# A change to a kernel

A Trainium2 kernel in Tile for eight cores. Each change is traced through the code before it is run; then its result is given, and at the end why.

## The inputs

From the reference program:

~~~python
kernel_name = 'mk_macaron_d1_jaxref_r8_d39879'
~~~

The reference program's inputs, by name, type and shape, before any split over the cores:

~~~text
L0_attn_x: bfloat16 [16, 256, 128]
L0_attn_Wq: bfloat16 [128, 128]
L0_attn_bq: bfloat16 [128]
L0_attn_Wk: bfloat16 [128, 128]
L0_attn_bk: bfloat16 [128]
L0_attn_Wv: bfloat16 [128, 128]
L0_attn_bv: bfloat16 [128]
L0_attn_Wo: bfloat16 [128, 128]
L0_attn_bo: bfloat16 [128]
L0_ffn_wqkv: bfloat16 [2, 128, 1536]
L0_ffn_q_scale: bfloat16 [2, 64]
L0_ffn_k_scale: bfloat16 [2, 64]
L0_ffn_wo: bfloat16 [2, 512, 128]
L0_ffn_ln_g: bfloat16 [2, 128]
L0_ffn_ln_b: bfloat16 [2, 128]
L0_ffn_w1: bfloat16 [2, 128, 682]
L0_ffn_b1: bfloat16 [2, 682]
L0_ffn_w2: bfloat16 [2, 341, 128]
L0_ffn_b2: bfloat16 [2, 128]
~~~

## The kernel

This version passes the check below.

~~~python
import numpy as np
import ml_dtypes
import concourse.bass as bass
import concourse.tile as tile
from concourse import mybir
F32 = mybir.dt.float32
BF = mybir.dt.bfloat16
A = mybir.ActivationFunctionType
O = mybir.AluOpType
NCORE = 8
T = 256
HC = (114, 114, 113)
HO = (0, 114, 228)
HID = 341
def input_shard_spec():
    return {"L0_attn_x": (("core_a", "core_b", "hbm"), None, None)}
def _consts():
    bf = ml_dtypes.bfloat16
    p = np.arange(128)
    ident = np.eye(128, dtype=np.float32)
    cmat = ident - 1.0 / 128
    ones = np.full((128, 128), 1.0 / 128, np.float32)
    sel = (p[:, None] // 32 == p[None, :] // 32).astype(np.float32)
    i32 = (p[:, None] % 32 == np.arange(32)[None, :]).astype(np.float32)
    mk = np.zeros((128, 8, 128), np.float32)
    for s in range(8):
        q = 32 * s + p % 32
        k0 = 0 if s < 4 else (64 if s < 6 else 128)
        key = k0 + np.arange(128)
        ok = (key[None, :] <= q[:, None]) & (q[:, None] <= key[None, :] + 64)
        mk[:, s, :] = np.where(ok, 0.0, -1e30)
    c0 = np.concatenate([ident, cmat, ones], 1).astype(bf)
    drop = ident.copy()
    drop[127, :] = -1.0
    drop[:, 127] = 0.0
    e127 = np.zeros((128, 128), np.float32)
    e127[:, 127] = 1.0
    c1 = np.concatenate([sel, i32, drop, e127, mk.reshape(128, -1)], 1).astype(bf)
    half = np.arange(0, 64, 2, dtype=np.float64)
    inv = 1.0 / 10000.0 ** (half / 64)
    t = np.arange(T, dtype=np.float64)
    fr = inv[:, None] * t[None, :]
    base = (half + 0.4 * 64) / (1.4 * 64)
    sc = base[:, None] ** ((t[None, :] - T // 2) / 32.0)
    tabs = []
    for s in (sc * 8.0, 1.0 / sc):
        for tr in (np.cos(fr), np.sin(fr)):
            tabs.append(np.tile(tr * s, (4, 1)))
    tab = np.stack(tabs, 1).reshape(128, 4, 2, 128).transpose(0, 2, 1, 3).astype(bf)
    km = np.zeros((128, 4), np.float32)
    km[p, (p // 8) % 4] = 1.0
    return c0, c1, tab, km
class View:
    def __init__(self, vt, chain=()):
        self.vt, self.chain = vt, chain
    def _add(self, *step):
        return View(self.vt, self.chain + (step,))
    def __getitem__(self, i):
        return self._add("get", i)
    def rearrange(self, p, **kw):
        return self._add("rearrange", p, kw)
    def unsqueeze(self, d):
        return self._add("unsqueeze", d)
    def to_broadcast(self, sh):
        return self._add("to_broadcast", sh)
    def real(self):
        a = self.vt.tile
        for s in self.chain:
            if s[0] == "get":
                a = a[s[1]]
            elif s[0] == "rearrange":
                a = a.rearrange(s[1], **s[2])
            else:
                a = getattr(a, s[0])(s[1])
        return a
class VT(View):
    def __init__(self, tile_=None, psum=None, avail=0.0):
        self.vt, self.chain = self, ()
        self.tile, self.psum, self.avail = tile_, psum, avail
        self.writers, self.readers = [], []
        self.users = 0
        self.bank = None
def _real(a):
    return a.real() if isinstance(a, View) else a
class Op:
    def __init__(self, alts, reads, writes, tset, stream):
        self.alts, self.reads, self.writes, self.tset, self.stream = alts, reads, writes, tset, stream
        self.preds, self.succs = {}, []
        self.prio = 0.0
LAT = {("PE", "PE"): 0, ("DVE", "DVE"): 110, ("ACT", "ACT"): 150, ("POOL", "POOL"): 60}
def lat(a, b):
    if a == "SP":
        return 2000
    return LAT.get((a, b), 210 if a == "PE" else 160)
class Recorder:
    def __init__(self, nc, psum_pool):
        self.nc, self.pool = nc, psum_pool
        self.ops, self.stream = [], 0
    def psum(self, dt=F32):
        return VT(psum=dt)
    def emit(self, alts, out, ins, tset=None, after=()):
        outs_ = {o.vt for o in out}
        ins_ = {i.vt for i in ins if isinstance(i, View)}
        op = Op(alts, ins_, outs_, tset, self.stream)
        for p in after:
            op.preds[p] = True
        for t in ins_:
            for w in t.writers:
                if w is not op:
                    op.preds[w] = True
        for t in outs_:
            if t.readers or t in ins_:
                for p in t.readers + t.writers:
                    if p is not op:
                        op.preds[p] = True
                t.writers, t.readers = [], []
            elif t.psum is not None and t.writers:
                op.preds[t.writers[-1]] = True
        for t in ins_:
            t.readers.append(op)
        for t in outs_:
            t.writers.append(op)
        for t in ins_ | outs_:
            t.users += 1
        self.ops.append(op)
        return op
    def schedule(self, seed=0, noise=0.0, win=30.0, pen=0.0, bankw=0.0):
        rng = np.random.default_rng(seed)
        ops = self.ops
        pos = {o: i for i, o in enumerate(ops)}
        for o in ops:
            for p in o.preds:
                p.succs.append(o)
        for o in reversed(ops):
            best = 0.0
            for s in o.succs:
                best = max(best, s.prio + lat(o.alts[0][0], s.alts[0][0]))
            o.prio = best + min(a[1] for a in o.alts)
        for o in ops:
            o.prio += noise * rng.standard_normal()
        left = {o: len(o.preds) for o in ops}
        fin = {}
        eng = {"PE": 0.0, "ACT": 0.0, "DVE": 0.0, "POOL": 1500.0, "SP": 10500.0}
        banks = [0.0] * 8
        cur = EXP
        ready = [o for o in ops if not left[o]]
        order = []
        while ready:
            cands = []
            nfree = sum(b is not None for b in banks)
            bank_t = sorted(b for b in banks if b is not None)
            for o in ready:
                need = sum(1 for t in o.writes if t.psum is not None and t.bank is None)
                if need > nfree:
                    continue
                base = max([0.0] + [t.avail for t in o.reads])
                if need:
                    base = max(base, bank_t[need - 1])
                opts = []
                sw_ = {}
                for a in o.alts:
                    e = a[0]
                    rt = base
                    for p in o.preds:
                        rt = max(rt, fin[p][1] + lat(fin[p][0], e))
                    sw = 1283.0 if (e == "ACT" and o.tset and o.tset != cur) else 0.0
                    sw_[e] = sw
                    st = max(rt, eng[e] + sw)
                    opts.append((st + a[1], max(rt, eng[e]), st, a))
                f, key, st, a = min(opts, key=lambda z: z[0])
                cands.append((key + (pen if sw_[a[0]] else 0.0), st, f, o, a))
            assert cands, "PSUM deadlock"
            k0 = min(c[0] for c in cands)
            e0 = min(cands, key=lambda c: (c[0], -(c[3].prio - c[3].stream)))[4][0]
            cc = [c for c in cands if c[4][0] == e0 and c[0] <= k0 + win]
            key, st, f, o, a = max(cc, key=lambda c: (c[3].prio - c[3].stream, -pos[c[3]]))
            need = [t for t in o.writes if t.psum is not None and t.bank is None]
            for t in need:
                i = min((i for i in range(8) if banks[i] is not None), key=lambda i: banks[i])
                t.bank = i
                banks[i] = None
            e = a[0]
            if e == "ACT" and o.tset:
                cur = o.tset
            eng[e] = f if e != "SP" else st + 60
            fin[o] = (e, f)
            order.append((st, f, o, a))
            for t in o.reads | o.writes:
                t.users -= 1
                if t.psum is not None and t.users == 0:
                    banks[t.bank] = f + 160
            ready.remove(o)
            for s in o.succs:
                left[s] -= 1
                if not left[s]:
                    ready.append(s)
        assert len(order) == len(ops)
        return order
    def issue(self, order):
        cur = EXP
        for st, f, o, a in order:
            for t in o.writes:
                if t.psum is not None and t.tile is None:
                    t.tile = self.pool.tile([128, 512], t.psum, name=f"bk{t.bank}", tag=f"bk{t.bank}")
            if a[0] == "ACT" and o.tset and o.tset != cur:
                cur = o.tset
                self.nc.scalar.preload_act_table_set(cur)
            a[2]()
EXP = "natural_log_exp_and_others"
GELU = "gelu_and_others"
PECOL = 0.6
UWP = 2150
OFF00, OFF10, OFF01, OFF11 = 0.0, 500.0, 3000.0, 3500.0
PAIRS = ((0, 1),)
def kernel(tc, ins, outs):
    nc = tc.nc
    V, S, G, PE = nc.vector, nc.scalar, nc.gpsimd, nc.tensor
    X = {k.replace("L0_", ""): v[tuple(slice(None) for _ in v.shape)] for k, v in ins.items()}
    out = outs[0]
    c0, c1, tab, km = _consts()
    d_c0 = nc.inline_tensor(c0, name="c_c0")
    d_c1 = nc.inline_tensor(c1, name="c_c1")
    d_tab = nc.inline_tensor(tab, name="c_tab")
    d_km = nc.inline_tensor(km, name="c_km")
    import contextlib
    with contextlib.ExitStack() as st:
        cp = st.enter_context(tc.sbuf_pool(name="const", bufs=1))
        pB = st.enter_context(tc.psum_pool(name="pB", bufs=1))
        E_ = mybir.EngineType
        st.enter_context(tc.manual_schedule())
        R = Recorder(nc, pB)
        named = {}
        def sb(shape, dt, name, avail=0.0):
            if name not in named:
                named[name] = VT(cp.tile(shape, dt, name=name), avail=avail)
                named[name].nm = name
            return named[name]
        xin = sb([128, 2, 2, 128], BF, "xin", 2600)
        C0 = sb([128, 384], BF, "c0", 3000)
        C1 = sb([128, 416], BF, "c1", 4100)
        mk = sb([128, 8, 128], BF, "mk", 6100)
        scr = sb([4, 64], BF, "scr", 3600)
        rows = sb([7, 128], BF, "rows", 8000)
        wq0 = [sb([128, 1024], BF, f"wqkr{l}", 3800 + 6000 * l) for l in range(2)]
        wv0 = [sb([128, 512], BF, f"wv{l}", 5300 + 4800 * l) for l in range(2)]
        tabc = sb([128, 2, 4, 128], BF, "tabc", 4900)
        b1r = sb([1, 2, 682], BF, "b1r", 8000)
        wo = [sb([128, 4, 128], BF, f"wo{l}", 7000 + 4000 * l) for l in range(2)]
        w1r = [sb([128, 682], BF, f"w1r{l}", 8500 + 3000 * l) for l in range(2)]
        w2 = [sb([128, 3, 128], BF, f"w2{l}", 9200 + 3000 * l) for l in range(2)]
        aw = sb([128, 4, 128], BF, "aw", 13000)
        kmt = sb([128, 4], F32, "kmt", 13500)
        def ld(o, i, e=nc.sync):
            e.dma_start(out=_real(o), in_=i)
        ld(xin.rearrange("p b n c -> p b (n c)"), X["attn_x"].rearrange("b (p n) c -> p b (n c)", n=2))
        ld(C0[:], d_c0[:, :], nc.scalar)
        for i, n in enumerate("qk"):
            ld(scr[2 * i : 2 * i + 2, :], X[f"ffn_{n}_scale"], nc.scalar)
        ld(wq0[0][:], X["ffn_wqkv"][0, :, 0:1024])
        ld(C1[:], d_c1[:, 0:416], nc.scalar)
        ld(tabc[:], d_tab[:, :, :, :])
        ld(wv0[0][:], X["ffn_wqkv"][0, :, 1024:1536])
        ld(mk[:], d_c1[:, 416:].rearrange("p (s k) -> p s k", s=8))
        for l in range(2):
            if l:
                ld(wq0[l][:], X["ffn_wqkv"][l, :, 0:1024])
                ld(wv0[l][:], X["ffn_wqkv"][l, :, 1024:1536])
            ld(wo[l][:], X["ffn_wo"][l].rearrange("(c p) d -> p c d", p=128))
            if not l:
                ld(rows[0:2, :], X["ffn_ln_g"])
                ld(rows[2:4, :], X["ffn_ln_b"])
                ld(b1r[:], X["ffn_b1"].unsqueeze(0))
                ld(rows[4:5, :], X["attn_bq"].unsqueeze(0))
                ld(rows[5:6, :], X["attn_bo"].unsqueeze(0))
                ld(rows[6:7, :], X["attn_bv"].unsqueeze(0))
            ld(w1r[l][:], X["ffn_w1"][l])
            ld(w2[l][0:114, 0:2, :], X["ffn_w2"][l, 0:228, :].rearrange("(c p) d -> p c d", p=114))
            ld(w2[l][0:113, 2, :], X["ffn_w2"][l, 228:341, :])
            ld(w2[l][113:114, 2, :], X["ffn_b2"][l : l + 1, :])
        for i, n in enumerate(("Wq", "Wk", "Wv", "Wo")):
            ld(aw[:, i, :], X["attn_" + n])
        ld(kmt[:], d_km[:, :])
        ident, cmat, ones = C0[:, 0:128], C0[:, 128:256], C0[:, 256:384]
        sel, i32, drop, e127 = C1[:, 0:128], C1[:, 128:160], C1[:, 160:288], C1[0:1, 288:416]
        OFF = {(0, 0): OFF00, (1, 0): OFF10, (0, 1): OFF01, (1, 1): OFF11}
        CH = [(b, h) for h in range(2) for b in range(2)]
        epsT = sb([128, 1], F32, "eps")
        V.memset(epsT.real(), 1e-5)
        vaug = [[sb([128, 8, 65], BF, f"v{b}{n}") for n in range(3)] for b in range(2)]
        av = [[sb([128, 16, 9], BF, f"av{b}{n}") for n in range(2)] for b in range(2)]
        for b in range(2):
            for n in range(3):
                G.memset(vaug[b][n][:, :, 64:65].real(), 1.0)
            for n in range(2):
                G.memset(av[b][n][:, :, 8:9].real(), 1.0)
        hsT, oTs, gas, xs, xbs, kq, rls, hns = {}, {}, {}, {}, {}, {}, {}, {}
        for b, h in CH:
            k = f"{b}{h}"
            hsT[b, h] = [sb([128, 129], BF, f"hs{k}{n}") for n in range(2)]
            if h == 0:
                V.memset(hsT[b, h][0][64:128, 0:1].real(), 0.0)
            V.memset(hsT[b, h][0][0:64, 128:129].real(), 0.0)
            oTs[b, h] = sb([128, 4, 130], BF, f"oT{k}")
            gas[b, h] = sb([128, 3, 130], BF, f"ga{k}")
            V.memset(gas[b, h][:, 2, :].real(), 1.0)
            for t_ in (oTs[b, h], gas[b, h]):
                if h == 0:
                    V.memset(t_[:, :, 0:1].real(), 0.0)
                V.memset(t_[:, :, 129:130].real(), 0.0)
            xs[b, h] = sb([128, 128], F32, f"x{k}")
            xbs[b, h] = sb([128, 128], BF, f"xb{k}")
            kq[b, h] = [sb([128, 2, 2, 128 + 64 * h], BF, f"qk{k}{u}") for u in range(2)]
            hns[b, h] = sb([128, 128], BF, f"hg{k}")
            V.memset(hns[b, h][96:128, :].real(), 1.0)
            rls[b, h] = sb([128, 48], F32, f"rl{k}")
        cols = sb([128, 7], F32, "cols")
        colb = sb([128, 7], BF, "colb")
        csc = sb([128, 2, 4], F32, "csc")
        screp = sb([4, 2, 4, 32], BF, "screp")
        w1 = [sb([128, 682], BF, f"w1{l}") for l in range(2)]
        wqk = [[sb([128, 2, 128], BF, f"wqk{l}{u}") for u in range(4)] for l in range(2)]
        tabs = {(l, h): sb([128, 2, 2, 2, 128], BF, f"tab{l}{h}") for l in range(2) for h in range(2)}
        bop = sb([128, 1], F32, "bop")
        idf = sb([128, 128], F32, "idf")
        def d1(n):
            return 1.042 * n + 65
        def d2(n):
            return 0.521 * n + 65
        def act(o, i, f, n, tset=None, **kw):
            ns = 0.833 * n + 51 + (93 if any(isinstance(v, View) for v in kw.values()) else 0)
            def fn():
                S.activation(_real(o), _real(i), f, **{k: _real(v) for k, v in kw.items()})
            R.emit([("ACT", ns, fn)], [o], [i] + list(kw.values()), tset)
        def tt(o, a, b, op, ns, pool=None, sq=None):
            alts = [("DVE", ns, lambda: V.tensor_tensor(_real(o), _real(a), _real(b), op=op))]
            if pool:
                alts.append(("POOL", pool, lambda: G.tensor_tensor(_real(o), _real(a), _real(b), op=op)))
            if sq:
                alts.append(("ACT", sq, lambda: S.activation(_real(o), _real(a), A.Square)))
            return R.emit(alts, [o], [a, b])
        def ts(o, a, s1, s2, ns, pool=None, **kw):
            alts = [("DVE", ns, lambda: V.tensor_scalar(_real(o), _real(a), _real(s1), _real(s2), **kw))]
            if pool:
                alts.append(("POOL", pool, lambda: G.tensor_scalar(_real(o), _real(a), _real(s1), _real(s2), **kw)))
            R.emit(alts, [o], [a, s1, s2])
        def stt(o, a, s, b, ns, **kw):
            R.emit([("DVE", ns, lambda: V.scalar_tensor_tensor(_real(o), _real(a), _real(s), _real(b), **kw))], [o], [a, s, b])
        def copy(o, i, act_n=None, dve=None, pool=None):
            alts = []
            if act_n:
                alts.append(("ACT", 0.833 * act_n + 51, lambda: S.activation(_real(o), _real(i), A.Copy)))
            if dve:
                alts.append(("DVE", dve, lambda: V.tensor_copy(_real(o), _real(i))))
            if pool:
                alts.append(("POOL", pool, lambda: G.tensor_copy(_real(o), _real(i))))
            R.emit(alts, [o], [i])
        def mm(o, l, r, n, start=True, stop=True, **kw):
            return (o, [l, r], n, lambda: PE.matmul(_real(o), _real(l), _real(r), start=start, stop=stop, **kw))
        def tr(o, i, n, k=None):
            id_ = ident if k is None else ident[0:k, 0:k]
            return (o, [i, ident], n, lambda: PE.transpose(_real(o), _real(i), id_.real()))
        def pe(calls, conc=1, after=()):
            ns = sum(max(c[2], 32) for c in calls) * PECOL / conc
            def fn():
                for c in calls:
                    c[3]()
            return R.emit([("PE", ns, fn)], [c[0] for c in calls], [v for c in calls for v in c[1]], after=after)
        def setup_wqk(l):
            for u in (0, 2, 1, 3):
                copy(
                    wqk[l][u].rearrange("p j (h d) -> p j h d", h=4),
                    wq0[l][:, 256 * u : 256 * u + 256].rearrange("p (h j d) -> p j h d", h=4, j=2),
                    dve=130,
                    pool=330,
                )
        def setup_scales():
            copy(screp[:].rearrange("p j r d -> p r j d"), scr[:].rearrange("p (j d) -> p j d", j=2).unsqueeze(1).to_broadcast([4, 4, 2, 32]), dve=130)
            pt = R.psum(BF)
            pe([tr(pt[:, 4 * j : 4 * j + 4], screp[:, j].rearrange("p r d -> p (r d)"), 4, 4) for j in range(2)])
            copy(csc[:].rearrange("p j i -> p (j i)"), pt[:, 0:8], dve=75)
        def setup_cols():
            pt = R.psum(BF)
            pe([tr(pt[:, 0:7], rows[:, :], 7, 7)])
            copy(cols[:], pt[:, 0:7], dve=75)
            copy(colb[:], pt[:, 0:7], dve=75)
        def setup_tab(l, h):
            t_ = tabs[l, h]
            for i in range(2):
                ca = csc[:, 0, 2 * i + l : 2 * i + l + 1]
                cb = csc[:, 1, 2 * i + l : 2 * i + l + 1]
                ts(t_[:, i, :, 0, :], tabc[:, h, 2 * i : 2 * i + 2, :], ca, None, 140, pool=620, op0=O.mult)
                ts(t_[:, i, 0, 1, :], tabc[:, h, 2 * i, :], cb, None, 110, pool=600, op0=O.mult)
                ts(t_[:, i, 1, 1, :], tabc[:, h, 2 * i + 1, :], cb, -1.0, 110, pool=600, op0=O.mult, op1=O.mult)
        def setup_w1(l):
            dl = sb([128, 128], BF, f"dl{l}")
            ts(dl[:], drop, cols[:, l : l + 1], None, 110, op0=O.mult)
            copy(dl[:, 127:128], colb[:, 2 + l : 3 + l], dve=70)
            for o in (0, HID):
                pb = R.psum()
                pe([
                    mm(pb[:, 0:HID], dl[:], w1r[l][:, o : o + HID], HID, True, False),
                    mm(pb[:, 0:HID], e127, b1r[0:1, l, o : o + HID], HID, False, True),
                ])
                copy(w1[l][:, o : o + HID], pb[:, 0:HID], dve=d1(HID), act_n=HID)
        def setup_attn():
            pb = R.psum()
            pe([mm(pb[:, 0:1], aw[:, 3, :], colb[:, 6:7], 64)])
            tt(bop[:], pb[:, 0:1], cols[:, 5:6], O.add, 75)
        def norm(k, xb):
            pc = R.psum()
            xc = pc[:, 0:128]
            pe([mm(xc, cmat, xb, 128)])
            sq = sb([128, 128], BF, f"nsq{k}")
            act(sq[:], xc, A.Square, 128)
            pv = R.psum()
            pe([mm(pv[:, 0:128], ones, sq[:], 128)])
            lv = sb([128, 128], F32, f"nlv{k}")
            act(lv[:], pv[:, 0:128], A.Ln, 128, EXP, bias=epsT[:])
            rs = sb([128, 128], F32, f"nrs{k}")
            act(rs[:], lv[:], A.Exp, 178, EXP, scale=-0.5)
            return xc, rs
        def shifted(pw, l_, rhs):
            cs = []
            n = len(l_)
            for i, (w, r) in enumerate(zip(l_, rhs)):
                cs.append(mm(pw[0:64, 0:129], w[:, 0:64], r[:, 1:130], 80, i == 0, i == n - 1))
                cs.append(mm(pw[64:128, 0:129], w[:, 64:128], r[:, 0:129], 80, i == 0, i == n - 1))
            return cs
        def ffn_attention(b, h, l, li):
            R.stream = OFF[b, h]
            k = f"{b}{h}"
            hs, hs2 = hsT[b, h]
            vs = vaug[b]
            tts = []
            pss = R.psum()
            for u in range(2):
                pp = R.psum()
                ppv = pp[:].rearrange("p (i j t) -> p i j t", i=2, j=2)
                pe([mm(ppv[:, i, j, :], wqk[l][u + 2 * i][:, j, :], hs[:, 0:128], 128) for i in range(2) for j in range(2)])
                q = sb([128, 2, 2, 128], BF, f"q{k}{u}")
                copy(q[:], ppv, act_n=512, dve=598)
                sq = sb([128, 2, 2, 128], BF, f"sq{k}{u}")
                tt(sq[:], q[:], q[:], O.mult, d2(512), pool=1105, sq=520)
                po_ = pss[:, T * u : T * u + T].rearrange("p (i t) -> p i t", i=2)
                pe([mm(po_, sel, sq[:, :, j, :], T, j == 0, j == 1) for j in range(2)])
                uw = sb([128, 2, 2, 2, 128], BF, f"uw{k}{u}")
                tt(uw[:], q[:].unsqueeze(2).to_broadcast([128, 2, 2, 2, 128]), tabs[l, h][:], O.mult, 600, pool=UWP)
                t_ = sb([128, 2, 2, 128], BF, f"tt{k}{u}")
                tt(t_[:], uw[:, :, 0], uw[:, :, 1, ::-1, :], O.add, d2(512), pool=1105)
                tts.append(t_)
            lr = sb([128, 2, 2, 128], F32, f"lr{k}")
            act(lr[:].rearrange("p u i t -> p (u i t)"), pss[:], A.Ln, 512, EXP)
            r0 = sb([128, 2, 2, 128], BF, f"r0{k}")
            act(r0[:], lr[:], A.Exp, 562, EXP, scale=-0.5)
            r = sb([128, 2, 2, 128], BF, f"r{k}")
            ts(r[:], r0[:], 1e12, None, 200, op0=O.min)
            pp = R.psum()
            pe([mm(pp[:], hs[:, 0:128], wv0[l][:], 512)])
            copy(vs[h][:, :, 0:64], pp[:].rearrange("p (h d) -> p h d", h=8), act_n=512, dve=598)
            o_, i_ = (vs[2][0:64], vs[0][64:128]) if h == 0 else (vs[2][64:128], vs[1][0:64])
            R.emit([("SP", 200, lambda: nc.sync.dma_start(out=_real(o_), in_=_real(i_)))], [o_], [i_])
            kt = kq[b, h]
            k0 = 64 * h
            aft = []
            for u in range(2):
                aft.append(tt(kt[u][:, :, :, k0 : k0 + 128], tts[u][:], r[:, u].unsqueeze(2).to_broadcast([128, 2, 2, 128]), O.mult, d2(512), pool=1105))
                if h == 0:
                    copy(kq[b, 1][u][:, 1, :, 0:64], kt[u][:, 1, :, 64:128], pool=200)
            pb = [R.psum() for _ in range(4)]
            pv = [p_[:, 0:T].rearrange("p (u q) -> p u q", u=2) for p_ in pb]
            cs = []
            for s in range(4):
                for g in range(4):
                    rr = slice(32 * g, 32 * g + 32)
                    cs.append(mm(pv[g][:, :, 32 * s : 32 * s + 32], mk[rr, 4 * h + s, :], i32[rr, :].unsqueeze(1).to_broadcast([32, 2, 32]), 64,
                                 s == 0, False, tile_position=(32 * g, 0)))
            pe(cs, conc=4, after=aft[:1])
            blocks = ((0, 0, 128),) if h == 0 else ((0, 0, 64), (64, 64, 128))
            for u in range(2):
                cs = []
                for c, q0, q1 in blocks:
                    for j in range(2):
                        for g in range(4):
                            rr = slice(32 * g, 32 * g + 32)
                            cs.append(mm(pv[g][:, u, q0:q1], kt[u][rr, 1, j, c : c + 128], kt[u][rr, 0, j, k0 + q0 : k0 + q1], max(q1 - q0, 100),
                                         False, u == 1 and j == 1 and q1 == 128, tile_position=(32 * g, 0)))
                pe(cs, conc=3.5)
            Ps = []
            for g in range(4):
                P = sb([128, 2, 128], BF, f"P{k}{g}")
                act(P[:], pv[g], A.Exp, T, EXP)
                Ps.append(P)
            on = [sb([128, 4, 64], BF, f"on{k}{u}") for u in range(2)]
            pt = R.psum(BF)
            for u in range(2):
                po = R.psum()
                pov = po[:, 0:260].rearrange("p (i d) -> p i d", i=4)
                cs = []
                for g in range(4):
                    hd = 4 * u + g
                    if h == 0:
                        cs.append(mm(pov[:, g, :], Ps[g][:, u, :], vs[0][:, hd, :], 80))
                    else:
                        cs.append(mm(pov[0:64, g, :], Ps[g][:, u, 0:64], vs[2][:, hd, :], 60))
                        cs.append(mm(pov[64:128, g, :], Ps[g][:, u, 64:128], vs[1][:, hd, :], 60))
                pe(cs)
                c_ = 8 * li + 4 * u
                sl = rls[b, h][:, c_ : c_ + 4]
                R.emit([("DVE", 560, lambda u=u, pov=pov, sl=sl: (
                    V.reciprocal(_real(sl), _real(pov[:, :, 64])),
                    V.tensor_tensor(_real(on[u][:]), _real(pov[:, :, 0:64]),
                                    _real(sl.unsqueeze(2).to_broadcast([128, 4, 64])), op=O.mult)))], [on[u], rlk[b, h]], [pov])
                pe([tr(pt[:, 256 * u + 128 * c : 256 * u + 128 * c + 128], on[u][:, 2 * c : 2 * c + 2, :].rearrange("p e d -> p (e d)"), 128) for c in range(2)])
            oT = oTs[b, h]
            copy(oT[:, :, 1:129], pt[:, 0:512].rearrange("p (c t) -> p c t", c=4), act_n=512, dve=598)
            if h == 0:
                copy(oTs[b, 1][:, :, 0:1], oT[:, :, 128:129], pool=90)
            pw = R.psum()
            cs = shifted(pw, [wo[l][:, c, :] for c in range(4)], [oT[:, c] for c in range(4)])
            pe(cs)
            tt(hs2[:], hs[:], pw[:, 0:129], O.add, d1(129))
        mine = [sb([64, 2, 2, 128], BF, f"mine{h}") for h in range(2)]
        every = [cp.tile([64, 8, 512], BF, name=f"every{h}") for h in range(2)]
        rlk = {c: VT() for c in CH}
        def ffn_in(b, h, l):
            R.stream = OFF[b, h]
            k = f"{b}{h}"
            hs2 = hsT[b, h][1]
            xc, rs = norm(k, hs2[:, 0:128])
            hn = hns[b, h]
            tt(hn[0:127, :], xc[0:127], rs[0:127, :], O.mult, d1(128))
            pgs = []
            for cc in ((0, 1), (2,)):
                pg = R.psum()
                n = HC[cc[0]]
                m = len(cc)
                cs = []
                for i, o in enumerate([HID + HO[c] for c in cc] + [HO[c] for c in cc]):
                    cs.append(mm(pg[0:n, 128 * i : 128 * i + 128], w1[l][:, o : o + n], hn[:], 128))
                pe(cs)
                pgs.append(pg)
            return pgs
        def ffn_gelu(bs, h, pgs):
            R.stream = OFF[bs[-1], h]
            gls = {b: sb([128, 3, 128], BF, f"gl{b}{h}") for b in bs}
            def fn():
                for b in bs:
                    p0, p1 = pgs[b]
                    S.activation(_real(gls[b][0:114, 0:2, :].rearrange("p c t -> p (c t)")), _real(p0[0:114, 0:256]), A.Gelu)
                    S.activation(_real(gls[b][0:113, 2, :]), _real(p1[0:113, 0:128]), A.Gelu)
            R.emit([("ACT", len(bs) * 422, fn)], list(gls.values()), [p_ for b in bs for p_ in pgs[b]], GELU)
            return gls
        def ffn_out(b, h, l, pgs, gl, last=False):
            R.stream = OFF[b, h]
            hs, hs2 = hsT[b, h]
            ga = gas[b, h]
            x, xb = xs[b, h], xbs[b, h]
            if l:
                stt(x[0:64, :], hs2[0:64, 0:128], 0.5, x[0:64, :], d1(128), op0=O.mult, op1=O.add)
                stt(x[64:128, :], hs2[64:128, 1:129], 0.5, x[64:128, :], d1(128), op0=O.mult, op1=O.add)
            if last:
                xt = sb([64, 2, 128], F32, f"xt{b}{h}")
                px = R.psum()
                xv = x[:].rearrange("c (p n) -> c n p", n=2)
                pe([mm(px[0:64, 128 * n : 128 * n + 128], xv[:, n, :], idf[:], 512, is_transpose=True) for n in range(2)])
                copy(xt[:].rearrange("p n c -> p (n c)"), px[0:64, 0:T], act_n=T, dve=d1(T))
            tt(ga[0:114, 0:2, 1:129], pgs[0][0:114, 256:512].rearrange("p (c t) -> p c t", c=2), gl[0:114, 0:2, :], O.mult, d1(256))
            tt(ga[0:113, 2, 1:129], pgs[1][0:113, 128:256], gl[0:113, 2, :], O.mult, d1(128))
            pw = R.psum()
            K = 114
            if last:
                gv = [ga[0:K, c, 1:129].rearrange("k (p n) -> k n p", n=2) for c in range(3)]
                pe([mm(pw[0:64, 128 * n : 128 * n + 128], gv[c][:, n, :], w2[l][0:K, c, :], 128, c == 0, c == 2) for n in range(2) for c in range(3)])
                stt(mine[h][:, b].rearrange("p n c -> p (n c)"), pw[0:64, 0:T], 0.5, xt[:].rearrange("p n c -> p (n c)"), d1(T), op0=O.mult, op1=O.add)
            elif l:
                pe([mm(pw[:, 0:128], w2[l][0:K, c, :], ga[0:K, c, 1:129], 128, c == 0, c == 2) for c in range(3)])
                stt(xb[:], pw[:, 0:128], 0.5, x[:], d1(128), op0=O.mult, op1=O.add)
                stt(x[:], pw[:, 0:128], 0.5, x[:], d1(128), op0=O.mult, op1=O.add)
            else:
                if h == 0:
                    copy(gas[b, 1][0:114, :, 0:1], ga[0:114, :, 128:129], pool=90)
                pe(shifted(pw, [w2[l][0:K, c, :] for c in range(3)], [ga[0:K, c] for c in range(3)]))
                tt(hs[:], hs2[:], pw[:, 0:129], O.add, d1(129))
        def ffn_start(b, h):
            R.stream = OFF[b, h]
            xc, rs = norm(f"{b}{h}", xbs[b, h][:])
            hs = hsT[b, h][0]
            tt(hs[0:64, 0:128], xc[0:64], rs[0:64, :], O.mult, d1(128))
            tt(hs[64:128, 1:129], xc[64:128], rs[64:128, :], O.mult, d1(128))
            if h == 0:
                copy(hsT[b, 1][0][64:128, 0:1], hs[64:128, 128:129], pool=90)
        def ffn(f):
            for b, h in CH:
                ffn_start(b, h)
            for l in range(2):
                for h in range(2):
                    for b in range(2):
                        ffn_attention(b, h, l, 2 * f + l)
                    pgs = [ffn_in(b, h, l) for b in range(2)]
                    gls = {}
                    for bs in PAIRS:
                        gls.update(ffn_gelu(bs, h, pgs))
                    for b in range(2):
                        ffn_out(b, h, l, pgs[b], gls[b], f == 1 and l == 1)
        kzs = {c: sb([128, 4, 128], BF, f"akz{c[0]}{c[1]}") for c in CH}
        def attn(b, h):
            R.stream = OFF[b, h]
            k = f"{b}{h}"
            x, xb = xs[b, h], xbs[b, h]
            xc, rs = norm(k, xb[:])
            hn = sb([128, 128], BF, f"hn{k}")
            tt(hn[:], xc, rs[:], O.mult, d1(128))
            pp = R.psum()
            pe([mm(pp[:, 0:128], aw[:, 0, :], hn[:], 128), mm(pp[:, 128:256], aw[:, 1, :], hn[:], 128)])
            qT = sb([128, 128], BF, f"aq{k}")
            act(qT[:], pp[:, 0:128], A.Identity, 128, bias=cols[:, 4:5])
            kz = kzs[b, h]
            tt(kz[:], pp[:, 128:256].unsqueeze(1).to_broadcast([128, 4, 128]), kmt[:].unsqueeze(2).to_broadcast([128, 4, 128]), O.mult, d1(512))
            vs = av[b]
            pv = R.psum()
            pe([mm(pv[:, 0:128], hn[:], aw[:, 2, :], 128)])
            copy(vs[h][:, :, 0:8], pv[:, 0:128].rearrange("p (h d) -> p h d", h=16), act_n=128, dve=d1(128))
            sc = 1.0 / float(np.sqrt(8.0))
            Pt = {}
            for kh in range(h + 1):
                for g in range(4):
                    r0, r1 = 32 * g, 32 * g + 32
                    ps = R.psum()
                    pe([mm(ps[:, 128 * m : 128 * m + 128], kzs[b, kh][r0:r1, m, :], qT[r0:r1, :], 128, tile_position=(r0, 0)) for m in range(4)])
                    P = sb([128, 4, 128], BF, f"aP{k}{kh}{g}")
                    act(P[:], ps[:].rearrange("p (j t) -> p j t", j=4), A.Exp, 512, EXP, scale=sc)
                    if kh == h:
                        R.emit([("POOL", 560, lambda P=P: G.affine_select(_real(P[:]), _real(P[:]), [[0, 4], [1, 128]], O.is_ge, 0.0, base=0, channel_multiplier=-1))], [P], [P])
                    for m in range(4):
                        Pt[kh, 4 * g + m] = P[:, m, :]
            po = R.psum()
            pov = po[:, 0:144].rearrange("p (h d) -> p h d", h=16)
            cs = []
            for hd in range(16):
                for kh in range(h + 1):
                    cs.append(mm(pov[:, hd, :], Pt[kh, hd], vs[kh][:, hd, :], 50, kh == 0, kh == h))
            pe(cs)
            on = sb([128, 16, 8], BF, f"aon{k}")
            sl = rls[b, h][:, 32:48]
            R.emit([("DVE", 500, lambda: (
                V.reciprocal(_real(sl), _real(pov[:, :, 8])),
                V.tensor_tensor(_real(on[:]), _real(pov[:, :, 0:8]), _real(sl.unsqueeze(2).to_broadcast([128, 16, 8])), op=O.mult)))], [on, rlk[b, h]], [pov])
            oT = R.psum(BF)
            pe([tr(oT[:, 0:128], on[:].rearrange("p h d -> p (h d)"), 128)])
            oS = sb([128, 128], BF, f"aoT{k}")
            copy(oS[:], oT[:, 0:128], dve=d1(128), act_n=128)
            pw = R.psum()
            pe([mm(pw[:, 0:128], aw[:, 3, :], oS[:], 128)])
            stt(xb[:], pw[:, 0:128], bop[:], x[:], 290, op0=O.add, op1=O.add)
            stt(x[:], pw[:, 0:128], bop[:], x[:], 290, op0=O.add, op1=O.add)
        def load_x(b):
            R.stream = 0.0
            pt = R.psum(BF)
            pe([tr(pt[:, 128 * n : 128 * n + 128], xin[:, b, n, :], 128) for n in range(2)])
            ptv = pt[:, 0:T].rearrange("c (n p) -> c n p", n=2)
            for h in range(2):
                copy(xbs[b, h][:].rearrange("c (p n) -> c n p", n=2), ptv[:, :, 64 * h : 64 * h + 64], dve=d1(128))
                copy(xs[b, h][:].rearrange("c (p n) -> c n p", n=2), ptv[:, :, 64 * h : 64 * h + 64], act_n=128)
        load_x(0)
        load_x(1)
        setup_wqk(0)
        setup_scales()
        setup_tab(0, 0)
        setup_tab(0, 1)
        setup_cols()
        setup_w1(0)
        setup_wqk(1)
        setup_tab(1, 0)
        setup_tab(1, 1)
        setup_w1(1)
        setup_attn()
        copy(idf[:], ident, dve=140, pool=200)
        ffn(0)
        for b, h in CH:
            attn(b, h)
        ffn(1)
        S.preload_act_table_set(EXP)
        order = R.schedule()
        R.issue(order)
        with tc.collective(replica_groups=[list(range(8))], shared_outs=[e[:] for e in every], sems=2) as cc:
            for h in range(2):
                cc.remote_dma_broadcast_einops(
                    every[h][:], mine[h].tile[:].rearrange("p b n c -> p (b n c)"), remote_sem=cc.sems[h], repeat="R p f -> S p R f"
                )
            for h in range(2):
                cc.wait_inc(cc.sems[h], 16, acquire=[every[h][:]])
        for h in range(2):
            for i in range(2):
                (nc.scalar if i else nc.sync).dma_start(
                    out=out[8 * i : 8 * i + 8, 128 * h : 128 * h + 128].rearrange("b (p n) c -> p b (n c)", n=2),
                    in_=every[h][:, 4 * i : 4 * i + 4, :].rearrange("p r (b f) -> p (r b) f", b=2),
                )
~~~

## The check

Each version is built for the chip and then run in the instruction-level simulator with its race detector on. The run must end, and the outputs must be finite and agree with the reference within bounds. A version can fail by a data race, a semaphore race, a deadlock, NaN or inf, wrong values, a read of memory that it has not written, or a refusal by the build. The simulator fills memory that was never written with NaN and refuses most reads of bytes that still belong to an earlier tile. Tile gives a tile its slot at its first write; tiles of one tag take their slots in the order in which the code first writes them, while other ready work may be reordered; a deadlock over slots is found when the kernel is built. The race detector takes semaphore waits and drains, with what follows from them, as order. Queue order serves between TensorE's matmuls and transposes, except in the row-tile case below; on another engine it does not order a compute instruction's write after an earlier compute instruction's read, whatever the distance. It also counts as data races, when nothing orders them, two engines on one PSUM bank and 32-partition quadrant, reads included; two matmuls from different row tiles of one tiling mode into one bank and quadrant; and two Pool instructions in which different Q7 cores both read or both write the same 16 partitions, the cores being counted from each operand's start partition. A wait on an engine's compute instruction covers its earlier compute instructions. Most reads of SBUF or PSUM bytes last written under another tensor's name are refused, padding included.

## Change 1, to the kernel above

~~~diff
--- before.py
+++ after.py
@@ -86,7 +86,7 @@
     def __init__(self, alts, reads, writes, tset, stream):
         self.alts, self.reads, self.writes, self.tset, self.stream = alts, reads, writes, tset, stream
         self.preds, self.succs = {}, []
-        self.prio = 0.0
+        self.prio = self.boost = 0.0
 LAT = {("PE", "PE"): 0, ("DVE", "DVE"): 110, ("ACT", "ACT"): 150, ("POOL", "POOL"): 60}
 def lat(a, b):
     if a == "SP":
@@ -124,7 +124,7 @@
             t.users += 1
         self.ops.append(op)
         return op
-    def schedule(self, seed=0, noise=0.0, win=30.0, pen=0.0, bankw=0.0):
+    def schedule(self, seed=0, noise=0.0, win=30.0, pen=0.0, plain=False):
         rng = np.random.default_rng(seed)
         ops = self.ops
         pos = {o: i for i, o in enumerate(ops)}
@@ -137,7 +137,7 @@
                 best = max(best, s.prio + lat(o.alts[0][0], s.alts[0][0]))
             o.prio = best + min(a[1] for a in o.alts)
         for o in ops:
-            o.prio += noise * rng.standard_normal()
+            o.prio += o.boost + noise * rng.standard_normal()
         left = {o: len(o.preds) for o in ops}
         fin = {}
         eng = {"PE": 0.0, "ACT": 0.0, "DVE": 0.0, "POOL": 1500.0, "SP": 10500.0}
@@ -208,6 +208,7 @@
             a[2]()
 EXP = "natural_log_exp_and_others"
 GELU = "gelu_and_others"
+LO, HI = 1e-30, 1e30
 PECOL = 0.6
 UWP = 2150
 OFF00, OFF10, OFF01, OFF11 = 0.0, 500.0, 3000.0, 3500.0
@@ -222,6 +223,12 @@
     d_c1 = nc.inline_tensor(c1, name="c_c1")
     d_tab = nc.inline_tensor(tab, name="c_tab")
     d_km = nc.inline_tensor(km, name="c_km")
+    p_ = np.arange(128)[:, None]
+    kk = np.arange(192)[None, :]
+    m0 = np.where((kk <= p_) & (p_ <= kk + 64), 0.0, -1e30)
+    m1 = np.where((kk + 64 <= p_ + 128) & (p_ + 128 <= kk + 128), 0.0, -1e30)
+    mc = np.where(np.arange(256)[None, :] - 128 <= p_, 0.0, -1e30)
+    d_mq = nc.inline_tensor(np.concatenate([m0, m1, mc], 1).astype(ml_dtypes.bfloat16), name="c_mq")
     import contextlib
     with contextlib.ExitStack() as st:
         cp = st.enter_context(tc.sbuf_pool(name="const", bufs=1))
@@ -237,8 +244,8 @@
             return named[name]
         xin = sb([128, 2, 2, 128], BF, "xin", 2600)
         C0 = sb([128, 384], BF, "c0", 3000)
-        C1 = sb([128, 416], BF, "c1", 4100)
-        mk = sb([128, 8, 128], BF, "mk", 6100)
+        C1 = sb([128, 160], BF, "c1", 4100)
+        mkr = sb([128, 1280], BF, "mk", 6300)
         scr = sb([4, 64], BF, "scr", 3600)
         rows = sb([7, 128], BF, "rows", 8000)
         wq0 = [sb([128, 1024], BF, f"wqkr{l}", 3800 + 6000 * l) for l in range(2)]
@@ -247,20 +254,22 @@
         b1r = sb([1, 2, 682], BF, "b1r", 8000)
         wo = [sb([128, 4, 128], BF, f"wo{l}", 7000 + 4000 * l) for l in range(2)]
         w1r = [sb([128, 682], BF, f"w1r{l}", 8500 + 3000 * l) for l in range(2)]
-        w2 = [sb([128, 3, 128], BF, f"w2{l}", 9200 + 3000 * l) for l in range(2)]
+        w2 = [sb([115, 3, 128], BF, f"w2{l}", 9200 + 3000 * l) for l in range(2)]
+        for l in range(2):
+            G.memset(w2[l].real(), 0.0)
         aw = sb([128, 4, 128], BF, "aw", 13000)
         kmt = sb([128, 4], F32, "kmt", 13500)
         def ld(o, i, e=nc.sync):
             e.dma_start(out=_real(o), in_=i)
         ld(xin.rearrange("p b n c -> p b (n c)"), X["attn_x"].rearrange("b (p n) c -> p b (n c)", n=2))
         ld(C0[:], d_c0[:, :], nc.scalar)
+        ld(C1[:], d_c1[:, 0:160], nc.scalar)
         for i, n in enumerate("qk"):
             ld(scr[2 * i : 2 * i + 2, :], X[f"ffn_{n}_scale"], nc.scalar)
         ld(wq0[0][:], X["ffn_wqkv"][0, :, 0:1024])
-        ld(C1[:], d_c1[:, 0:416], nc.scalar)
         ld(tabc[:], d_tab[:, :, :, :])
         ld(wv0[0][:], X["ffn_wqkv"][0, :, 1024:1536])
-        ld(mk[:], d_c1[:, 416:].rearrange("p (s k) -> p s k", s=8))
+        ld(mkr[:], d_c1[:, 160:])
         for l in range(2):
             if l:
                 ld(wq0[l][:], X["ffn_wqkv"][l, :, 0:1024])
@@ -276,12 +285,13 @@
             ld(w1r[l][:], X["ffn_w1"][l])
             ld(w2[l][0:114, 0:2, :], X["ffn_w2"][l, 0:228, :].rearrange("(c p) d -> p c d", p=114))
             ld(w2[l][0:113, 2, :], X["ffn_w2"][l, 228:341, :])
-            ld(w2[l][113:114, 2, :], X["ffn_b2"][l : l + 1, :])
+            ld(w2[l][114:115, 2, :], X["ffn_b2"][l : l + 1, :])
         for i, n in enumerate(("Wq", "Wk", "Wv", "Wo")):
             ld(aw[:, i, :], X["attn_" + n])
         ld(kmt[:], d_km[:, :])
         ident, cmat, ones = C0[:, 0:128], C0[:, 128:256], C0[:, 256:384]
-        sel, i32, drop, e127 = C1[:, 0:128], C1[:, 128:160], C1[:, 160:288], C1[0:1, 288:416]
+        sel, i32, drop, e127 = C1[:, 0:128], C1[:, 128:160], mkr[:, 0:128], mkr[0:1, 128:256]
+        mk = mkr[:, 256:].rearrange("p (s k) -> p s k", s=8)
         OFF = {(0, 0): OFF00, (1, 0): OFF10, (0, 1): OFF01, (1, 1): OFF11}
         CH = [(b, h) for h in range(2) for b in range(2)]
         epsT = sb([128, 1], F32, "eps")
@@ -302,7 +312,7 @@
             V.memset(hsT[b, h][0][0:64, 128:129].real(), 0.0)
             oTs[b, h] = sb([128, 4, 130], BF, f"oT{k}")
             gas[b, h] = sb([128, 3, 130], BF, f"ga{k}")
-            V.memset(gas[b, h][:, 2, :].real(), 1.0)
+            V.memset(gas[b, h].real(), 1.0)
             for t_ in (oTs[b, h], gas[b, h]):
                 if h == 0:
                     V.memset(t_[:, :, 0:1].real(), 0.0)
@@ -317,7 +327,9 @@
         colb = sb([128, 7], BF, "colb")
         csc = sb([128, 2, 4], F32, "csc")
         screp = sb([4, 2, 4, 32], BF, "screp")
-        w1 = [sb([128, 682], BF, f"w1{l}") for l in range(2)]
+        w1 = [sb([128, 684], BF, f"w1{l}") for l in range(2)]
+        for l in range(2):
+            G.memset(w1[l][:, 682:684].real(), 0.0)
         wqk = [[sb([128, 2, 128], BF, f"wqk{l}{u}") for u in range(4)] for l in range(2)]
         tabs = {(l, h): sb([128, 2, 2, 2, 128], BF, f"tab{l}{h}") for l in range(2) for h in range(2)}
         bop = sb([128, 1], F32, "bop")
@@ -426,6 +438,22 @@
                 cs.append(mm(pw[0:64, 0:129], w[:, 0:64], r[:, 1:130], 80, i == 0, i == n - 1))
                 cs.append(mm(pw[64:128, 0:129], w[:, 64:128], r[:, 0:129], 80, i == 0, i == n - 1))
             return cs
+        safe = [False]
+        def row_max(o, c, s_, m_):
+            sm = sb([128, 256], F32, "smx")
+            def fn():
+                t_ = _real(sm[:, 0 : _real(s_).shape[-1]])
+                V.tensor_tensor(t_, _real(s_), _real(m_), op=O.add)
+                V.tensor_reduce(_real(o[:, c : c + 1]), t_, axis=mybir.AxisListType.X, op=O.max)
+            R.emit([("DVE", 600, fn)], [o, sm], [s_, m_])
+        def neg(o, n):
+            nb_ = sb([128, n], BF, f"nmb{n}")
+            R.emit([("DVE", 80, lambda: V.tensor_scalar(_real(nb_[:]), _real(o[:]), -1.0, None, op0=O.mult))], [nb_], [o])
+            return nb_
+        def sub_max(pv_, nb_, c, stop):
+            w_ = sb([128, 128], BF, "nmw")
+            copy(w_[:], nb_[:, c : c + 1].to_broadcast([128, 128]), dve=110)
+            pe([mm(pv_, w_[:], ident, 128, False, stop)])
         def ffn_attention(b, h, l, li):
             R.stream = OFF[b, h]
             k = f"{b}{h}"
@@ -466,6 +494,17 @@
                 aft.append(tt(kt[u][:, :, :, k0 : k0 + 128], tts[u][:], r[:, u].unsqueeze(2).to_broadcast([128, 2, 2, 128]), O.mult, d2(512), pool=1105))
                 if h == 0:
                     copy(kq[b, 1][u][:, 1, :, 0:64], kt[u][:, 1, :, 64:128], pool=200)
+            if safe[0]:
+                nmx = sb([128, 8], F32, "nmx")
+                nk = 128 + 64 * h
+                for u in range(2):
+                    for g in range(4):
+                        rr = slice(32 * g, 32 * g + 32)
+                        pq = R.psum()
+                        pe([mm(pq[:, 0:nk], kt[u][rr, 0, j, k0 : k0 + 128], kt[u][rr, 1, j, 0:nk], nk, j == 0, j == 1, tile_position=(32 * g, 0)) for j in range(2)])
+                        row_max(nmx, 4 * u + g, pq[:, 0:nk], mkq[:, h, 0:nk])
+                nmb = neg(nmx, 8)
+                aft = R.ops[-1:]
             pb = [R.psum() for _ in range(4)]
             pv = [p_[:, 0:T].rearrange("p (u q) -> p u q", u=2) for p_ in pb]
             cs = []
@@ -483,8 +522,11 @@
                         for g in range(4):
                             rr = slice(32 * g, 32 * g + 32)
                             cs.append(mm(pv[g][:, u, q0:q1], kt[u][rr, 1, j, c : c + 128], kt[u][rr, 0, j, k0 + q0 : k0 + q1], max(q1 - q0, 100),
-                                         False, u == 1 and j == 1 and q1 == 128, tile_position=(32 * g, 0)))
+                                         False, u == 1 and j == 1 and q1 == 128 and not safe[0], tile_position=(32 * g, 0)))
                 pe(cs, conc=3.5)
+                if safe[0]:
+                    for g in range(4):
+                        sub_max(pv[g][:, u, :], nmb, 4 * u + g, u == 1)
             Ps = []
             for g in range(4):
                 P = sb([128, 2, 128], BF, f"P{k}{g}")
@@ -522,6 +564,19 @@
         mine = [sb([64, 2, 2, 128], BF, f"mine{h}") for h in range(2)]
         every = [cp.tile([64, 8, 512], BF, name=f"every{h}") for h in range(2)]
         rlk = {c: VT() for c in CH}
+        okt = sb([128, 4, 48], BF, "okt")
+        flag = sb([1, 1], mybir.dt.int32, "flag")
+        def check_sums(b, h):
+            rl, t1 = rls[b, h], sb([128, 48], BF, f"okl{b}{h}")
+            sl = okt[:, 2 * h + b, :]
+            R.emit([("DVE", 110, lambda: V.tensor_scalar(_real(t1[:]), _real(rl[:]), LO, None, op0=O.is_ge))], [t1], [rlk[b, h]]).boost = 9000
+            R.emit([("DVE", 115, lambda: V.scalar_tensor_tensor(_real(sl), _real(rl[:]), HI, _real(t1[:]), op0=O.is_le, op1=O.mult))], [okt], [rlk[b, h], t1]).boost = 9000
+        def check_all():
+            pf = R.psum()
+            pe([mm(pf[0:1, 0:192], ones[:, 0:1], okt[:].rearrange("p c n -> p (c n)"), 192)]).boost = 9000
+            fm = sb([1, 1], F32, "fm")
+            R.emit([("DVE", 270, lambda: V.tensor_reduce(_real(fm[:]), _real(pf[0:1, 0:192]), axis=mybir.AxisListType.X, op=O.min))], [fm], [pf]).boost = 9000
+            R.emit([("DVE", 70, lambda: V.tensor_scalar(_real(flag[:]), _real(fm[:]), 0.999, None, op0=O.is_lt))], [flag], [fm]).boost = 9000
         def ffn_in(b, h, l):
             R.stream = OFF[b, h]
             k = f"{b}{h}"
@@ -529,26 +584,18 @@
             xc, rs = norm(k, hs2[:, 0:128])
             hn = hns[b, h]
             tt(hn[0:127, :], xc[0:127], rs[0:127, :], O.mult, d1(128))
-            pgs = []
-            for cc in ((0, 1), (2,)):
-                pg = R.psum()
-                n = HC[cc[0]]
-                m = len(cc)
-                cs = []
-                for i, o in enumerate([HID + HO[c] for c in cc] + [HO[c] for c in cc]):
-                    cs.append(mm(pg[0:n, 128 * i : 128 * i + 128], w1[l][:, o : o + n], hn[:], 128))
-                pe(cs)
-                pgs.append(pg)
+            pgs = [R.psum() for _ in range(2)]
+            for i in range(2):
+                o = HID * (1 - i)
+                pe([mm(pgs[i][0:114, 128 * c : 128 * c + 128], w1[l][:, o + 114 * c : o + 114 * c + 114], hn[:], 128) for c in range(3)])
             return pgs
         def ffn_gelu(bs, h, pgs):
             R.stream = OFF[bs[-1], h]
             gls = {b: sb([128, 3, 128], BF, f"gl{b}{h}") for b in bs}
             def fn():
                 for b in bs:
-                    p0, p1 = pgs[b]
-                    S.activation(_real(gls[b][0:114, 0:2, :].rearrange("p c t -> p (c t)")), _real(p0[0:114, 0:256]), A.Gelu)
-                    S.activation(_real(gls[b][0:113, 2, :]), _real(p1[0:113, 0:128]), A.Gelu)
-            R.emit([("ACT", len(bs) * 422, fn)], list(gls.values()), [p_ for b in bs for p_ in pgs[b]], GELU)
+                    S.activation(_real(gls[b][0:114].rearrange("p c t -> p (c t)")), _real(pgs[b][0][0:114, 0:384]), A.Gelu)
+            R.emit([("ACT", len(bs) * 371, fn)], list(gls.values()), [pgs[b][0] for b in bs], GELU)
             return gls
         def ffn_out(b, h, l, pgs, gl, last=False):
             R.stream = OFF[b, h]
@@ -564,10 +611,9 @@
                 xv = x[:].rearrange("c (p n) -> c n p", n=2)
                 pe([mm(px[0:64, 128 * n : 128 * n + 128], xv[:, n, :], idf[:], 512, is_transpose=True) for n in range(2)])
                 copy(xt[:].rearrange("p n c -> p (n c)"), px[0:64, 0:T], act_n=T, dve=d1(T))
-            tt(ga[0:114, 0:2, 1:129], pgs[0][0:114, 256:512].rearrange("p (c t) -> p c t", c=2), gl[0:114, 0:2, :], O.mult, d1(256))
-            tt(ga[0:113, 2, 1:129], pgs[1][0:113, 128:256], gl[0:113, 2, :], O.mult, d1(128))
+            tt(ga[0:114, :, 1:129], pgs[1][0:114, 0:384].rearrange("p (c t) -> p c t", c=3), gl[0:114], O.mult, d1(384))
             pw = R.psum()
-            K = 114
+            K = 115
             if last:
                 gv = [ga[0:K, c, 1:129].rearrange("k (p n) -> k n p", n=2) for c in range(3)]
                 pe([mm(pw[0:64, 128 * n : 128 * n + 128], gv[c][:, n, :], w2[l][0:K, c, :], 128, c == 0, c == 2) for n in range(2) for c in range(3)])
@@ -578,7 +624,7 @@
                 stt(x[:], pw[:, 0:128], 0.5, x[:], d1(128), op0=O.mult, op1=O.add)
             else:
                 if h == 0:
-                    copy(gas[b, 1][0:114, :, 0:1], ga[0:114, :, 128:129], pool=90)
+                    copy(gas[b, 1][0:115, :, 0:1], ga[0:115, :, 128:129], pool=90)
                 pe(shifted(pw, [w2[l][0:K, c, :] for c in range(3)], [ga[0:K, c] for c in range(3)]))
                 tt(hs[:], hs2[:], pw[:, 0:129], O.add, d1(129))
         def ffn_start(b, h):
@@ -622,11 +668,27 @@
             copy(vs[h][:, :, 0:8], pv[:, 0:128].rearrange("p (h d) -> p h d", h=16), act_n=128, dve=d1(128))
             sc = 1.0 / float(np.sqrt(8.0))
             Pt = {}
+            if safe[0]:
+                nmx = sb([128, 16], F32, "nmx16")
+                nk = 128 + 128 * h
+                for hd in range(16):
+                    rr = slice(32 * (hd // 4), 32 * (hd // 4) + 32)
+                    pq = R.psum()
+                    pe([mm(pq[:, 128 * kh : 128 * kh + 128], qT[rr, :], kzs[b, kh][rr, hd % 4, :], 128, tile_position=(32 * (hd // 4), 0)) for kh in range(h + 1)])
+                    row_max(nmx, hd, pq[:, 0:nk], mkc[:, 128 - 128 * h : 256])
+                nmb = neg(nmx, 16)
+                aft = R.ops[-1:]
             for kh in range(h + 1):
                 for g in range(4):
                     r0, r1 = 32 * g, 32 * g + 32
                     ps = R.psum()
-                    pe([mm(ps[:, 128 * m : 128 * m + 128], kzs[b, kh][r0:r1, m, :], qT[r0:r1, :], 128, tile_position=(r0, 0)) for m in range(4)])
+                    if safe[0]:
+                        for m in range(4):
+                            sl_ = ps[:, 128 * m : 128 * m + 128]
+                            pe([mm(sl_, kzs[b, kh][r0:r1, m, :], qT[r0:r1, :], 128, True, False, tile_position=(r0, 0))], after=aft)
+                            sub_max(sl_, nmb, 4 * g + m, True)
+                    else:
+                        pe([mm(ps[:, 128 * m : 128 * m + 128], kzs[b, kh][r0:r1, m, :], qT[r0:r1, :], 128, tile_position=(r0, 0)) for m in range(4)])
                     P = sb([128, 4, 128], BF, f"aP{k}{kh}{g}")
                     act(P[:], ps[:].rearrange("p (j t) -> p j t", j=4), A.Exp, 512, EXP, scale=sc)
                     if kh == h:
@@ -661,6 +723,11 @@
             for h in range(2):
                 copy(xbs[b, h][:].rearrange("c (p n) -> c n p", n=2), ptv[:, :, 64 * h : 64 * h + 64], dve=d1(128))
                 copy(xs[b, h][:].rearrange("c (p n) -> c n p", n=2), ptv[:, :, 64 * h : 64 * h + 64], act_n=128)
+        def program():
+            ffn(0)
+            for b, h in CH:
+                attn(b, h)
+            ffn(1)
         load_x(0)
         load_x(1)
         setup_wqk(0)
@@ -675,13 +742,31 @@
         setup_w1(1)
         setup_attn()
         copy(idf[:], ident, dve=140, pool=200)
-        ffn(0)
+        program()
         for b, h in CH:
-            attn(b, h)
-        ffn(1)
+            check_sums(b, h)
+        check_all()
         S.preload_act_table_set(EXP)
         order = R.schedule()
         R.issue(order)
+        bad = nc.values_load(flag.tile[0:1, 0:1], min_val=0, max_val=1)
+        with tc.If(bad > 0):
+            mkq = sb([128, 2, 192], BF, "mkq")
+            mkc = sb([128, 256], BF, "mkc")
+            for t_ in named.values():
+                t_.writers, t_.readers, t_.avail = [], [], 0.0
+            for t_ in rlk.values():
+                t_.writers, t_.readers = [], []
+            ld(mkq[:], d_mq[:, 0:384].rearrange("p (h k) -> p h k", h=2))
+            ld(mkc[:], d_mq[:, 384:640])
+            R = Recorder(nc, pB)
+            safe[0] = True
+            S.preload_act_table_set(EXP)
+            load_x(0)
+            load_x(1)
+            program()
+            order = R.schedule(plain=True)
+            R.issue(order)
         with tc.collective(replica_groups=[list(range(8))], shared_outs=[e[:] for e in every], sems=2) as cc:
             for h in range(2):
                 cc.remote_dma_broadcast_einops(
~~~

### Trace

**Step 1. Hunks in order.**
- `Op` gains `boost`. `schedule` swaps `bankw` for `plain` and adds `o.boost` to the priority.
- `LO, HI` and the mask table `d_mq` (128 × 640) are new.
- `C1` shrinks to 160 columns; `mkr` (1280) takes `drop`, `e127` and `mk`.
- `w2` becomes [115,3,128], zeroed by Pool, with the bias at row 114. `gas` is all ones. `w1` has 684 columns.
- `row_max`, `neg` and `sub_max` share the tiles `smx`, `nmx`, `nmb8`/`nmb16` and `nmw`.
- Safe branches enter `ffn_attention` and `attn`.
- `check_sums` and `check_all` produce `flag`.
- `ffn_in`, `ffn_gelu` and `ffn_out` work in three equal chunks of 114, with K = 115.
- A runtime `tc.If(bad > 0)` records the whole program again with `safe[0] = True`, scheduled by `R.schedule(plain=True)`.

**Step 2. Constant offsets.** `c1` is sel 128, i32 32, drop 128, e127 128, mk 1024, in all 1440. `d_c1[:, 160:]` has 1280 columns. Drop falls at 0:128, e127 at 128:256, mk at 256:1280. The slices agree.

**Step 3. Is every byte of w2 and w1 written?** For `w2`, rows 0:114 of chunks 0 and 1, rows 0:113 of chunk 2 and row 114 of chunk 2 come by DMA. `G.memset(w2[l].real(), 0.0)` covers the rest. The largest w1 slice is 341 + 228 + 114 = 683, within 684; columns 682:684 have a Pool memset. No unwritten byte is read.

**Step 4. Does the padded hidden unit leak?** In chunk 2, row 113 of the gate uses column 682, which is zero, so Gelu gives 0. Row 113 of the value half uses column 341, which is finite. Their product is 0, and `w2` row 113 of chunk 2 is 0 as well. The bias uses row 114 of `ga`, which stays 1 in columns 1:129 because only `ga[0:114, ...]` is written there. Boundary columns 0 (h = 0) and 129 are cleared on all partitions, and the h = 1 column is copied over 0:115. The values hold.

**Step 5. Gelu and banks on the main path.** Each `pgs[i]` holds 3 × 128 = 384 fp32 columns, 1536 bytes of a 2 KiB bank. Both PSUM operands are read singly, by ACT and by DVE. The product tile has one PSUM and one SBUF input, which the Trainium skill's PSUM page allows (one PSUM tensor input at most).

**Step 6. The flag.** `rls` columns: `8 * li + 4 * u` for li 0..3 fills 0:32 and `attn` fills 32:48, so all 48 are written before `check_sums`. `okt[:, 2 * h + b, :]` covers four slots. The matmul with `ones` sums 128 × 1/128 = 1, and 1 < 0.999 is false, so the flag is 0 on ordinary data. The branch is then skipped at run time, but Python still records and schedules it at build.

**Step 7. What does `plain=True` do?** The printed `schedule` body never reads `plain`. The safe program therefore goes through the same greedy list scheduler, with eight banks. Its exit is `assert cands, "PSUM deadlock"`, reached when no ready op has `need <= nfree`.

**Step 8. Dependencies of the safe attention.** Each (b, h) records eight score matmuls, each taking one `pq` bank; `row_max` frees that bank.
- `row_max` writes `nmx`, whose last reader is the previous chain's `neg`. So chain n's `row_max` waits for neg of chain n−1.
- `neg` writes `nmb8`, whose readers are the previous chain's `sub_max` copies. So neg n waits for all `sub_max` copies of chain n−1.
- Those copies alternate on `nmw` with matmuls into `pv`, which follow the mask op of chain n−1.
- The mask op `pe(cs, conc=4, after=aft[:1])` first-writes four tiles in `pb`, so need = 4.
The `pq` matmuls themselves wait for none of this; they need only `kt`.

**Step 9. Can later chains starve the mask op?** The four chains of one layer start together; chains 3 and 4 (h = 1) depend on h = 0 only for boundary columns and 64 keys, and OFF only lowers their priority. Take the moment neg 2 is done. Mask 2 needs four banks. Chain 3's `pq` ops, ready earlier, hold what was free while they waited for neg 2. Now `row_max` 3 frees one bank per 600 ns, at f + 160. With `need > nfree`, mask 2 hits `continue` and is no candidate, so its high priority does not count. The freed bank goes to a ready `pq` of chain 4, at key f + 160.

**Step 10. Does the circle close?** Chain 4's `row_max` waits for neg 3, neg 3 for the `sub_max` copies of chain 2, those for mask 2, and mask 2 for four banks. Chain 4 has eight `pq` ops, enough to take the banks as they come free. Then nothing ready fits and the assertion stops the build. The same can happen a chain earlier: `pq` 3 holds banks, `row_max` 3 waits for neg 2, neg 2 for chain 1's copies, and those for mask 1.

**Step 11. How certain is it?** It needs chains 3 and 4 to finish `kt` before mask 2 has four banks. `row_max` occupies DVE for 8 × 600 = 4800 ns per chain, and `sub_max` steps leave DVE gaps between PE round trips, in which `r` and `kt` of the later chains fit; ACT and Pool do the rest. There are four layer passes in which it can happen. It is not proved by hand: the priorities favour the earlier chains, and a lag could leave four banks free.

**Step 12. Is the safe `attn` exposed too?** There each `ps` needs one bank and outranks later `pq` ops, so a freed bank goes to it first. That part makes progress.

**Step 13. Rest of the branch.** Masks: 192 + 192 + 256 = 640, and `mkc[:, 128 - 128 * h : 256]` is right for both h. `named` and `rlk` have their histories cleared before re-recording, and the inner functions see the rebound `R`. How `values_load` and `If` behave under `manual_schedule` is not printed.

**Step 14. Weighing.** The main path appears sound in values, writes and operand rules. The open danger is at build: the safe program run through an unreserved greedy allocator, where one-bank `pq` ops can hold banks in a circle with the four-bank mask op, `plain` having no effect. The forecast is a deadlock over PSUM banks found when the kernel is built, with a pass as the main alternative if the later chains lag.

Verdict before the run: it deadlocks (chance of passing: 42 in 100).

### Result

The version passed the check.

## Why change 1 passed

A near version was refused by the build:

~~~text
AssertionError: PSUM deadlock
~~~

From that version to this one:

~~~diff
--- before.py
+++ after.py
@@ -449,5 +449,5 @@
         def neg(o, n):
             nb_ = sb([128, n], BF, f"nmb{n}")
-            ts(nb_[:], o[:], -1.0, None, 80, op0=O.mult)
+            R.emit([("DVE", 80, lambda: V.tensor_scalar(_real(nb_[:]), _real(o[:]), -1.0, None, op0=O.mult))], [nb_], [o])
             return nb_
         def sub_max(pv_, nb_, c, stop):
@@ -505,4 +505,5 @@
                         row_max(nmx, 4 * u + g, pq[:, 0:nk], mkq[:, h, 0:nk])
                 nmb = neg(nmx, 8)
+                aft = R.ops[-1:]
             pb = [R.psum() for _ in range(4)]
             pv = [p_[:, 0:T].rearrange("p (u q) -> p u q", u=2) for p_ in pb]
@@ -677,4 +678,5 @@
                     row_max(nmx, hd, pq[:, 0:nk], mkc[:, 128 - 128 * h : 256])
                 nmb = neg(nmx, 16)
+                aft = R.ops[-1:]
             for kh in range(h + 1):
                 for g in range(4):
@@ -684,5 +686,5 @@
                         for m in range(4):
                             sl_ = ps[:, 128 * m : 128 * m + 128]
-                            pe([mm(sl_, kzs[b, kh][r0:r1, m, :], qT[r0:r1, :], 128, True, False, tile_position=(r0, 0))])
+                            pe([mm(sl_, kzs[b, kh][r0:r1, m, :], qT[r0:r1, :], 128, True, False, tile_position=(r0, 0))], after=aft)
                             sub_max(sl_, nmb, 4 * g + m, True)
                     else:
~~~

The weak place is the safe attention. One op, `pe(cs, conc=4, after=aft[:1])`, opens four PSUM tiles at once. Those banks come free only after `sub_max`, which needs `neg`, which needs eight `row_max` ops, each fed by a `pq` that needs a bank of its own.

In the printed code `aft = R.ops[-1:]` stands directly after `nmb = neg(nmx, 8)`, so the four banks open only once that chain's `pq` work is done. `sub_max` then asks for no new bank.

The near version lacks that line. There `aft[:1]` is the first `kt` product, so two chains could hold 2 × 4 = 8 banks while their `pq` ops waited for one. In `attn`, eight `ps` tiles could do the same; `after=aft` closes that. `AssertionError: PSUM deadlock` is the `assert cands` of `schedule`. The message does not say which site failed; the attention of the first `ffn` is likely.

The rewritten `neg` emits the same reads, writes and cost as `ts` did, so it is inert. The rule is code: `if need > nfree: continue`, with eight banks returned only at `t.users == 0`. No run of the conditional arm's arithmetic is shown.

On a chip. No chip run of this version is shown, and a pass in the simulator leaves that open.

The trace in hindsight. Step 8 is false where it says that chain n's `row_max` ops wait for neg n−1. Only the first does. In `emit`, `if t.readers or t in ins_` adds the old readers and then runs `t.writers, t.readers = [], []`. The other seven writers of `nmx` find no reader and get no such edge, so they can run and free their `pq` banks.

Steps 9 and 10 therefore fail: chain 4's eight `pq` ops cannot all stay blocked. A later chain keeps about one bank for its first `row_max`, so the four-bank mask op can still be served. Steps 11 and 14 rest on the same circle and fall with it. Running `emit` for two successive `row_max` calls of a later chain would have shown this.

No step quoted `aft = R.ops[-1:]`, the line that decides the case, and Step 12 passed `attn` without `after=aft`.

The missing edges leave another hazard untouched: a later chain's `row_max` may overwrite a column of the shared `nmx` before the earlier chain's `neg` reads it. The passing version has this, only inside the arm that ordinary data skips; no run of it is shown.

To carry over. When a recorded program with its own bank allocator gains ops that need banks midway, check that every op opening long-held banks comes after the ops whose banks its release depends on, or that such ops cannot between them hold all the banks. Derive each claimed wait by running the dependency recorder on successive writers of a shared tile.
